# A change to a kernel

A Trainium2 kernel in raw Bass. Each change is traced through the code before it is run; then its result is given, and at the end why.

## The inputs

From the reference program:

~~~python
kernel_name = 'mk_xattn_ffn_d2_seqx_r2_98ad44'
~~~

The reference program's inputs, by name, type and shape:

~~~text
x: float32 [4, 1024, 512]
ctx_1024: float32 [4, 64, 512]
mask_BxS2_bf1: bool [4, 64]
L0_ffn_rhs: float32 [512, 512]
L1_xattn_Wq: float32 [512, 1024]
L1_xattn_Wk: float32 [512, 1024]
L1_xattn_Wv: float32 [512, 1024]
L1_xattn_Wo: float32 [1024, 512]
L1_xattn_inv_temp: float32 [16]
L1_ffn_router_w: float32 [2, 8, 512]
L1_ffn_router_b: float32 [2, 8]
L1_ffn_expert_w: float32 [2, 8, 512, 512]
L1_ffn_expert_b: float32 [2, 8, 512]
~~~

## The kernel

This version passes the check below. Parts that the changes do not touch are left out, as marked.

~~~python
import concourse.bass as bass
from concourse import mybir
from contextlib import ExitStack
P = 128
BATCH, SEQ, D = 4, 1024, 512
KV = 64
HEADS, DH = 16, 64
TOPK = 32
EXPERTS, LAYERS, CHOICES = 8, 2, 2
TOKENS = BATCH * SEQ
TILES = TOKENS // P
TPB = SEQ // P
DC = D // P
PAIRS = HEADS // 2
G = 2
GROUPS = TILES // G
GPB = GROUPS // BATCH
SLOTS = (CHOICES * TOKENS + EXPERTS * (P - 1)) // P
# ... lines 19 to 21 left out
INT8_MAX = 127.0
# ... lines 23 to 33 left out
AX = mybir.AxisListType
HELD = {}
def wait_for(eng, sem, count):
    eng.wait_ge(sem, count)
    if not isinstance(count, int):
        eng.sem_inc(HELD["waited"], 1)
def free_slot(eng, released, t, depth, per=1):
    if not isinstance(t, int) or t >= depth:
        wait_for(eng, released, (t - depth + 1) * per)
def pipeline(eng, count, stages, slots=2):
    first = min(lag for lag, _ in stages)
    last = max(lag for lag, _ in stages) + count
    cuts = {first, last}
    for lag, _ in stages:
        cuts |= {lag, lag + slots, lag + count}
    cuts = sorted(cuts)
    def window(w, place, live):
        for lag, stage in live:
            stage(w - lag, (place - lag) % slots)
    for a, b in zip(cuts, cuts[1:]):
        live = [(lag, stage) for lag, stage in stages if lag <= a < lag + count]
        looped = (b - a) // slots * slots if all(a - lag >= slots for lag, _ in live) else 0
        if looped >= 2 * slots:
            with eng.Fori(0, looped // slots) as body:
                for n in range(slots):
                    window(body * slots + (a + n), a + n, live)
            a += looped
        for w in range(a, b):
            window(w, w, live)
def build(nc, x, ctxT, ctx, mask, rhs, WqT, Wk, Wv, Wo, inv_temp, rwT, rb, ewT, eb, out):
    top = ExitStack()
    with top:
        def scope(recycle=False):
# ... lines 67 to 73 left out
            def sb(name, shape, dt=fp32):
                return stack.enter_context(nc.sbuf_tensor(name, shape, dt))
            def ps(name, shape, dt=fp32):
                return stack.enter_context(nc.psum_tensor(name, shape, dt))
            def sem(name):
                if not recycle:
                    return stack.enter_context(nc.semaphore(name))
                used.append(nc.alloc_semaphore(name))
                return used[-1]
            return stack, sb, ps, sem
        keep, sb, ps, sem = scope()
        top.enter_context(keep)
        X = sb("X", [P, TILES, D])
        ident = sb("ident", [P, P])
        identb = sb("identb", [P, P], bf16)
        mhalf = sb("mhalf", [P, G])
        maskrow = sb("maskrow", [1, BATCH, HEADS // 2, KV], bf16)
        onesrow = sb("onesrow", [1, P], bf16)
        HELD["waited"] = sem("waited")
        hidden = nc.dram_tensor("hidden", (TOKENS, D), fp32, kind="Internal").ap()
        made = nc.dram_tensor("made", (SLOTS * P, D), fp32, kind="Internal").ap()
        constants(nc, scope, ident, identb, mhalf, onesrow, maskrow, mask)
        attention, asb, _, _ = scope()
        with attention:
            KT = asb("KT", [P, PAIRS, BATCH * KV])
            VT = asb("VT", [P, PAIRS, BATCH * KV])
            kv_prep(nc, scope, KT, VT, ctxT, Wk, Wv, inv_temp)
            phase_a(nc, scope, X, x, ctxT, ctx, ident, mhalf)
            phase_b(nc, scope, X, rhs, identb, mhalf)
            phase_c(nc, scope, X, KT, VT, WqT, Wo, ident, mhalf, maskrow, onesrow)
        routing, rsb, _, _ = scope()
        with routing:
            R = Routing(rsb)
            W = rsb("expert_W", [P, EXPERTS, DC, D])
            for layer in range(LAYERS):
                route(nc, scope, R, layer, X, W, ident, mhalf, rwT, rb, ewT, hidden, made)
                experts(nc, scope, R, layer, W, ident, eb, hidden, made)
            combine(nc, scope, R, X, made, out)
def constants(nc, scope, ident, identb, mhalf, onesrow, maskrow, mask):
    stack, sb, ps, sem = scope()
    with stack:
        m8 = sb("m8", [1, BATCH, KV], u8)
# ... lines 116 to 124 left out
        def _(pool):
            pool.memset(ident[:, :], 0.0).then_inc(zeroed, 1)
            pool.memset(identb[:, :], 0.0).then_inc(zeroed, 1)
# ... lines 128 to 130 left out
            for m in (ident, identb):
# ... lines 132 to 134 left out
        def _(dve):
            dve.wait_ge(mask_in, 16)
            for n in range(HEADS // 2):
                dve.tensor_scalar(maskrow[0:1, :, n, :], m8[0:1, :, :], 1.0, -MASKED, ALU.subtract, ALU.mult)
def kv_prep(nc, scope, KT, VT, ctxT, Wk, Wv, inv_temp):
    stack, sb, ps, sem = scope()
    with stack:
        cT = sb("cT", [P, DC, BATCH * KV])
# ... lines 143 to 146 left out
        pk = ps("pk", [P, 2, 512])
        pv = ps("pv", [P, 2, 512])
# ... lines 149 to 151 left out
        it_in = sem("it_in")
        it_done = sem("it_done")
        k_mm = sem("k_mm")
        v_mm = sem("v_mm")
        k_out = sem("k_out")
        v_out = sem("v_out")
        block = stack.enter_context(nc.Block())
        @block.sync
        def _(sp):
            sp.dma_start(cT[:, :, :], ctxT.rearrange("(k p) n -> p k n", p=P)).then_inc(c_in, 16)
            sp.dma_start(wk[:, :, :], Wk.rearrange("(k p) n -> p k n", p=P)).then_inc(wk_in, 16)
            sp.dma_start(wv[:, :, :], Wv.rearrange("(k p) n -> p k n", p=P)).then_inc(wv_in, 16)
            sp.dma_start(it[:, :], inv_temp).then_inc(it_in, 16)
        @block.tensor
        def _(pe):
            pe.wait_ge(c_in, 16)
            pe.wait_ge(wk_in, 16)
            pe.wait_ge(wv_in, 16)
            for p in range(PAIRS):
                for w, acc, done, released in ((wk, pk, k_mm, k_out), (wv, pv, v_mm, v_out)):
                    free_slot(pe, released, p, 2)
                    for k in range(DC):
                        mm = pe.matmul(acc[:, p % 2, 0:BATCH * KV], w[:, k, p * P:(p + 1) * P], cT[:, k, :],
                                       start=(k == 0), stop=(k == DC - 1))
                    mm.then_inc(done, 1)
        @block.scalar
        def _(act):
            act.wait_ge(it_done, 1)
            for p in range(PAIRS):
                act.wait_ge(k_mm, p + 1)
                act.activation(KT[:, p, :], pk[:, p % 2, 0:BATCH * KV], ACT.Identity,
                               scale=it8[:, p:p + 1]).then_inc(k_out, 1)
        @block.vector
        def _(dve):
            dve.wait_ge(it_in, 16)
            dve.tensor_scalar(it8[:, :], it[:, :], DH ** -0.5, None, ALU.mult).then_inc(it_done, 1)
            for p in range(PAIRS):
                dve.wait_ge(v_mm, p + 1)
                dve.tensor_copy(VT[:, p, :], pv[:, p % 2, 0:BATCH * KV]).then_inc(v_out, 1)
def rstd_steps(pool, rstd, nmr, mv, mhalf, chain, base, done):
    pool.tensor_scalar(rstd, mv[:, :, 1], LN_EPS, None, ALU.add).then_inc(chain, 1)
    pool.tensor_scalar(nmr, mv[:, :, 0], -1.0, None, ALU.mult).then_inc(chain, 1)
    wait_for(pool, chain, base + 2)
    pool.tensor_tensor(rstd, rstd, mhalf, ALU.pow).then_inc(chain, 1)
    wait_for(pool, chain, base + 3)
    pool.tensor_tensor(nmr, nmr, rstd, ALU.mult).then_inc(done, 1)
# ... lines 198 to 222 stand in the diff
        rstd_done = sem("a_rstd_done")
        y_done = sem("a_y_done")
        yT_mm = sem("a_yT_mm")
        yT_done = sem("a_yT_done")
        s_mm = sem("a_s_mm")
        nmax_done = sem("a_nmax_done")
        p_done = sem("a_p_done")
        pT_mm = sem("a_pT_mm")
        pT_done = sem("a_pT_done")
        rZ_done = sem("a_rZ_done")
        o_mm = sem("a_o_mm")
# ... lines 234 to 253 stand in the diff
                wait_for(dve, bn_done, i + 1)
                for g in range(G):
                    last = dve.bn_aggr(mv[:, s, g, :], bn[:, s, g, :])
# ... lines 257 to 310 stand in the diff
            def transpose_y(i, s):
                wait_for(pe, y_done, i + 1)
# ... lines 313 to 358 stand in the diff
        minus_round = sb("b_minus_round", [P, 1])
        psT = ps("b_psT", [P, 2, G, DC, P], bf16)
        psO = ps("b_psO", [P, 2, G, D])
        w_in = sem("b_w_in")
        w_chain = sem("b_w_chain")
        wmax_done = sem("b_wmax_done")
        wq_done = sem("b_wq_done")
        bn_done = sem("b_bn_done")
        mv_done = sem("b_mv_done")
        chain = sem("b_chain")
        rstd_done = sem("b_rstd_done")
        y_done = sem("b_y_done")
        amax_done = sem("b_amax_done")
        sc_chain = sem("b_sc_chain")
        v_done = sem("b_v_done")
        q_done = sem("b_q_done")
        qT_mm = sem("b_qT_mm")
        qT_done = sem("b_qT_done")
        o_mm = sem("b_o_mm")
        d_done = sem("b_d_done")
        x_done = sem("b_x_done")
        block = stack.enter_context(nc.Block())
        @block.sync
        def _(sp):
            sp.dma_start(w[:, :, :], rhs.rearrange("(k p) n -> p k n", p=P)).then_inc(w_in, 16)
        @block.vector
        def _(dve):
            dve.memset(minus_round[:, :], -ROUND).then_inc(w_chain, 1)
            dve.wait_ge(w_in, 16)
            dve.tensor_reduce(wabs[:, 0, :], w[:, :, :].rearrange("p k n -> p n k"), AX.X, ALU.max,
                              apply_absolute_value=True).then_inc(w_chain, 1)
            dve.wait_ge(wmax_done, 1)
            dve.tensor_scalar(wscale[:, :], wmax[:, :], 1e-12, 1.0 / INT8_MAX, ALU.max, ALU.mult).then_inc(w_chain, 1)
            dve.wait_ge(w_chain, 3)
            dve.reciprocal(winv[:, :], wscale[:, :]).then_inc(w_chain, 1)
            dve.wait_ge(w_chain, 4)
            for k in range(DC):
                dve.tensor_tensor(w[:, k, :], w[:, k, :], winv[:, :], ALU.mult).then_inc(w_chain, 1)
            dve.wait_ge(w_chain, 4 + DC)
            dve.tensor_scalar(w[:, :, :], w[:, :, :], INT8_MAX, -INT8_MAX, ALU.min, ALU.max).then_inc(w_chain, 1)
            dve.wait_ge(w_chain, 5 + DC)
            dve.tensor_scalar(w[:, :, :], w[:, :, :], ROUND, None, ALU.add).then_inc(w_chain, 1)
# ... lines 401 to 407 stand in the diff
                wait_for(dve, bn_done, i + 1)
                for g in range(G):
                    last = dve.bn_aggr(mv[:, s, g, :], bn[:, s, g, :])
                last.then_inc(mv_done, 1)
            def quantize(i, s):
                wait_for(dve, y_done, i + 1)
# ... lines 414 to 423 stand in the diff
                    last = dve.tensor_scalar(yt, yt, inv[:, s, g:g + 1], INT8_MAX, ALU.mult, ALU.min)
                last.then_inc(sc_chain, 1)
                wait_for(dve, sc_chain, i * 4 + 4)
                dve.tensor_scalar(y[:, s, :, :], y[:, s, :, :], -INT8_MAX, ROUND, ALU.max,
                                  ALU.add).then_inc(v_done, 1)
            def rescale(i, s):
# ... lines 430 to 458 stand in the diff
                last.then_inc(y_done, 1)
# ... lines 460 to 473 stand in the diff
            def transpose_q(i, s):
                wait_for(pe, q_done, i + 1)
# ... lines 476 to 492 stand in the diff
        M = sb("c_M", [P, 2, DC, HEADS * KV])
        U = sb("c_U", [P, 2, PAIRS, D])
        wq = sb("c_wq", [P, 2, D])
        KB = sb("c_KB", [P, 2, P])
        VB = sb("c_VB", [P, 2, P])
        wo = sb("c_wo", [P, 2, D])
        bn = sb("c_bn", [P, 2, 1, 6])
        mv = sb("c_mv", [P, 2, 1, 2])
        rstd = sb("c_rstd", [P, 2, 1])
        nmr = sb("c_nmr", [P, 2, 1])
        y = sb("c_y", [P, D])
        yT = sb("c_yT", [P, 2, DC, P])
        S = sb("c_S", [P, 2, HEADS, KV])
        W = sb("c_W", [P, HEADS, KV])
        top8 = sb("c_top8", [P, 4, HEADS, 8])
        nmax = sb("c_nmax", [P, HEADS])
        E = sb("c_E", [P, 2, HEADS, KV])
        Z = sb("c_Z", [P, HEADS])
        kept = sb("c_kept", [P, HEADS])
        den = sb("c_den", [P, HEADS])
        rden = sb("c_rden", [P, HEADS])
        aT = sb("c_aT", [P, PAIRS, P])
        psY = ps("c_psY", [P, DC, P])
        psS = ps("c_psS", [P, HEADS, KV])
        psA = ps("c_psA", [P, PAIRS, P])
        psO = ps("c_psO", [P, D])
        psM = ps("c_psM", [P, DC, P])
        psU = ps("c_psU", [P, D])
        wq_in = sem("c_wq_in")
        wo_in = sem("c_wo_in")
        blocks_zero = sem("c_blocks_zero")
        kb_done = sem("c_kb_done")
        vb_done = sem("c_vb_done")
        m_mm = sem("c_m_mm")
        m_done = sem("c_m_done")
        u_mm = sem("c_u_mm")
        u_done = sem("c_u_done")
        bn_done = sem("c_bn_done")
        mv_done = sem("c_mv_done")
        chain = sem("c_chain")
        rstd_done = sem("c_rstd_done")
        y_done = sem("c_y_done")
        yT_mm = sem("c_yT_mm")
        yT_done = sem("c_yT_done")
        s_mm = sem("c_s_mm")
        s_done = sem("c_s_done")
        topk = sem("c_topk")
        nmax_done = sem("c_nmax_done")
# ... lines 541 to 548 left out
        o_mm = sem("c_o_mm")
        x_done = sem("c_x_done")
# ... lines 551 to 556 left out
        def _(sp):
            def load_wq(u, s):
                free_slot(sp, m_mm, u, 2)
                sp.dma_start(wq[:, s, :], WqT[bass.ds((u % PAIRS) * P, P), :]).then_inc(wq_in, 16)
                wait_for(sp, wq_in, (u + 1) * 16)
            def load_wo(u, s):
                free_slot(sp, u_mm, u, 2)
                sp.dma_start(wo[:, s, :], Wo[bass.ds((u % PAIRS) * P, P), :]).then_inc(wo_in, 16)
                wait_for(sp, wo_in, (u + 1) * 16)
            pipeline(sp, PREPS, [(-8, load_wq), (-5, load_wo)])
        @block.vector
        def _(dve):
            def stats(t, s):
                free_slot(dve, rstd_done, t, 2)
                dve.bn_stats(bn[:, s, 0, :], X[:, t, :]).then_inc(bn_done, 1)
                wait_for(dve, bn_done, t + 1)
                dve.bn_aggr(mv[:, s, 0, :], bn[:, s, 0, :]).then_inc(mv_done, 1)
            def residual(t, s):
                wait_for(dve, o_mm, t + 1)
                dve.tensor_tensor(X[:, t, :], psO[:, :], X[:, t, :], ALU.add).then_inc(x_done, 1)
            def select(t, s):
                wait_for(dve, s_done, t + 1)
                free_slot(dve, nmax_done, t, 1)
                for r in range(ROUNDS):
                    if r:
                        for h in range(HEADS):
                            if h % HALF == 0:
                                wait_for(dve, topk, t * STEPS + 4 * r - 3 + h // HALF)
                            last = dve.match_replace(W[:, h, :], top8[:, r - 1, h, :],
                                                     (S[:, s, h, :] if r == 1 else W[:, h, :]), TAKEN)
                            if h % HALF == HALF - 1:
                                last.then_inc(topk, 1)
                    for h in range(HEADS):
                        if r and h % HALF == 0:
                            wait_for(dve, topk, t * STEPS + 4 * r - 1 + h // HALF)
                        last = dve.max(top8[:, r, h, :], (W[:, h, :] if r else S[:, s, h, :]))
                        if h % HALF == HALF - 1:
                            last.then_inc(topk, 1)
            def keep_top(t, s):
                wait_for(dve, e_done, t + 1)
                free_slot(dve, den_done, t, 1)
                for h in range(HEADS):
# ... lines 599 to 601 left out
                    last = dve.scalar_tensor_tensor(e, S[:, s, h, :], top8[:, ROUNDS - 1, h, 7:8], e,
                                                    ALU.is_ge, ALU.mult, accum_out=kept[:, h:h + 1])
                last.then_inc(kept_done, 1)
            def inverse(t, s):
                wait_for(dve, den_done, t + 1)
                free_slot(dve, a_done, t, 1)
                dve.reciprocal(rden[:, :], den[:, :]).then_inc(rden_done, 1)
            pipeline(dve, TILES, [(0, stats), (3, select), (4, inverse), (6, residual), (3, keep_top)])
        @block.gpsimd
        def _(pool):
            def rstds(t, s):
                wait_for(pool, mv_done, t + 1)
                free_slot(pool, y_done, t, 2)
                rstd_steps(pool, rstd[:, s, :], nmr[:, s, :], mv[:, s, :, :], mhalf[:, 0:1],
                           chain, t * 3, rstd_done)
            def negate_max(t, s):
                wait_for(pool, topk, t * STEPS + 2)
                free_slot(pool, e_done, t, 1)
                pool.tensor_scalar(nmax[:, :], top8[:, 0, :, 0], -1.0, None, ALU.mult).then_inc(nmax_done, 1)
            def denominator(t, s):
                wait_for(pool, kept_done, t + 1)
                free_slot(pool, rden_done, t, 1)
                pool.tensor_scalar(den[:, :], Z[:, :], NORM_EPS, None, ALU.mult).then_inc(den_chain, 1)
                wait_for(pool, den_chain, t + 1)
                pool.tensor_tensor(den[:, :], den[:, :], kept[:, :], ALU.add).then_inc(den_done, 1)
            def normalize(t, s):
                wait_for(pool, rden_done, t + 1)
                e = E[:, s, :, :]
                pool.tensor_tensor(e, e, rden[:, :].unsqueeze(2).to_broadcast([P, HEADS, KV]), ALU.mult).then_inc(a_done, 1)
            pool.memset(KB[:, :, :], 0.0).then_inc(blocks_zero, 1)
            pool.memset(VB[:, :, :], 0.0).then_inc(blocks_zero, 1)
            pipeline(pool, TILES, [(0, rstds), (3, negate_max), (4, normalize), (3, denominator)])
        @block.scalar
        def _(act):
            def norm(t, s):
                wait_for(act, rstd_done, t + 1)
                free_slot(act, yT_mm, t, 1)
                act.activation(y[:, :], X[:, t, :], ACT.Identity, bias=nmr[:, s, :],
                               scale=rstd[:, s, :]).then_inc(y_done, 1)
            def copy_yT(t, s):
                wait_for(act, yT_mm, t + 1)
                free_slot(act, s_mm, t, 2)
                act.activation(yT[:, s, :, :], psY[:, :, :], ACT.Copy).then_inc(yT_done, 1)
            def copy_M(u, s):
                wait_for(act, m_mm, u + 1)
                act.activation(M[:, (u // PAIRS) % 2, :, bass.ds((u % PAIRS) * P, P)], psM[:, :, :],
                               ACT.Copy).then_inc(m_done, 1)
            def copy_U(u, s):
                wait_for(act, u_mm, u + 1)
                act.activation(U[:, (u // PAIRS) % 2, u % PAIRS, :], psU[:, :], ACT.Copy).then_inc(u_done, 1)
            def exps(t, s):
                wait_for(act, nmax_done, t + 1)
                free_slot(act, den_done, t, 1)
                free_slot(act, aT_mm, t, 2)
                for h in range(HEADS):
                    last = act.activation(E[:, s, h, :], S[:, s, h, :], ACT.Exp, bias=nmax[:, h:h + 1],
                                          accum_out=Z[:, h:h + 1])
                last.then_inc(e_done, 1)
            def copy_aT(t, s):
                wait_for(act, aT_mm, t + 1)
                free_slot(act, o_mm, t, 1)
                act.activation(aT[:, :, :], psA[:, :, :], ACT.Copy).then_inc(aT_done, 1)
            def copy_S(t, s):
                wait_for(act, s_mm, t + 1)
                free_slot(act, kept_done, t, 2)
                act.activation(S[:, s, :, :], psS[:, :, :], ACT.Copy).then_inc(s_done, 1)
            def spread(u, s, T, B, used, done):
                free_slot(act, used, u, 2)
                for h in range(2):
                    at = slice(h * DH, (h + 1) * DH)
                    last = act.activation(B[at, s, at], T[at, u % PAIRS, bass.ds((u // PAIRS) * KV, KV)],
                                          ACT.Copy)
# ... lines 674 to 679 left out
            pipeline(act, TILES, [(5, copy_aT), (-8, spread_K), (-5, spread_V), (1, norm), (3, exps), (2, copy_S),
                                  (1, copy_yT), (-7, copy_M), (-4, copy_U)])
        @block.tensor
        def _(pe):
            def scores(t, s):
                wait_for(pe, yT_done, t + 1)
                wait_for(pe, m_done, (t // TPB) * PAIRS + PAIRS)
                free_slot(pe, s_done, t, 1)
                for n in range(2):
                    half = psS[:, n * HALF:(n + 1) * HALF, :]
                    pe.matmul(half, onesrow[:, :], maskrow[:, t // TPB, :, :], start=True, stop=False)
                    for k in range(DC):
                        mm = pe.matmul(half, yT[:, s, k, :], M[:, (t // TPB) % 2, k, n * 512:(n + 1) * 512],
                                       start=False, stop=(k == DC - 1))
                mm.then_inc(s_mm, 1)
            def make_M(u, s):
# ... lines 696 to 698 left out
                for k in range(DC):
                    mm = pe.matmul(psM[:, k, :], wq[:, s, k * P:(k + 1) * P], KB[:, s, :], start=True, stop=True)
                mm.then_inc(m_mm, 1)
# ... lines 702 to 707 left out
            def transpose_y(t, s):
                wait_for(pe, y_done, t + 1)
                free_slot(pe, yT_done, t, 1)
                for k in range(DC):
                    mm = pe.transpose(psY[:, k, :], y[:, k * P:(k + 1) * P], ident[:, :])
                mm.then_inc(yT_mm, 1)
            def transpose_a(t, s):
# ... lines 715 to 717 left out
                for n in range(PAIRS):
                    mm = pe.transpose(psA[:, n, :], a[:, n * P:(n + 1) * P], ident[:, :])
                mm.then_inc(aT_mm, 1)
            def values(t, s):
                wait_for(pe, aT_done, t + 1)
                wait_for(pe, u_done, (t // TPB) * PAIRS + PAIRS)
                free_slot(pe, x_done, t, 1)
                for n in range(PAIRS):
                    mm = pe.matmul(psO[:, :], aT[:, n, :], U[:, (t // TPB) % 2, n, :],
                                   start=(n == 0), stop=(n == PAIRS - 1))
                mm.then_inc(o_mm, 1)
            pipeline(pe, TILES, [(5, transpose_a), (2, scores), (5, values), (1, transpose_y), (-7, make_M),
# ... lines 730 to 743 left out
def gather_rows(pool, done, R, t, s, idx, picked, rows, made):
    pool.tensor_copy(idx[:, s, :, :], R.pos[:, bass.ds(t * G, G), :]).then_inc(picked, 1)
    wait_for(pool, picked, t + 1)
    for g in range(G):
        for c in range(CHOICES):
            pool.indirect_dma_start(rows[:, s, g, c, :], None, made,
                                    bass.IndirectOffsetOnAxis(ap=idx[:, s, g, c:c + 1], axis=0)).then_inc(done[s], 16)
def route(nc, scope, R, layer, X, W, ident, mhalf, rwT, rb, ewT, hidden, made):
    stack, sb, ps, sem = scope(recycle=True)
    with stack:
        L = f"r{layer}_"
        DEEP = 4
# ... lines 756 to 760 left out
        rows = sb(L + "rows", [P, DEEP, G, CHOICES, D])
# ... lines 762 to 786 left out
        psT = ps(L + "psT", [P, 2, G, DC, P])
        psL = ps(L + "psL", [P, 512])
        psR = ps(L + "psR", [P, 512])
        psN = ps(L + "psN", [P, 512])
        psI = ps(L + "psI", [P, 512])
# ... lines 792 to 808 left out
        if layer == 0:
            bn = sb(L + "bn", [P, DEEP, G, 6])
            mv = sb(L + "mv", [P, DEEP, G, 2])
            rstd = sb(L + "rstd", [P, DEEP, G])
            nmr = sb(L + "nmr", [P, DEEP, G])
# ... lines 814 to 816 left out
            rstd_done = sem(L + "rstd_done")
# ... lines 818 to 823 left out
        def free_rows(eng, i, s):
            free_slot(eng, hT_mm, i, DEEP)
            if not isinstance(i, int) or i >= DEEP:
                wait_for(eng, h_out[s], (i // DEEP) * 16)
        @block.sync
        def _(sp):
            sp.dma_start(rw[:, :, :], rwT[layer].rearrange("(k p) e -> p k e", p=P)).then_inc(w_in, 16)
            sp.dma_start(rbr[:, :], rb[layer:layer + 1, :]).then_inc(w_in, 16)
            def store_h(i, s):
                wait_for(sp, h_done, i + 1)
                sp.dma_start(hv[:, bass.ds(i * G, G), :], h[:, s, :, :]).then_inc(h_out[s], 16)
            for e in range(EXPERTS):
                sp.dma_start(W[:, e, :, :], ewT[layer, e].rearrange("(k p) n -> p k n", p=P)).then_inc(W_in[e], 16)
            pipeline(sp, GROUPS, [(0, store_h)], DEEP)
            for n in range(DEEP):
                sp.wait_ge(h_out[n], GROUPS // DEEP * 16)
# ... lines 840 to 842 left out
        def _(dve):
            def stats(i, s):
                free_slot(dve, rstd_done, i, DEEP)
                for g in range(G):
                    last = dve.bn_stats(bn[:, s, g, :], X[:, i * G + g, :])
                last.then_inc(bn_done, 1)
                wait_for(dve, bn_done, i + 1)
                for g in range(G):
                    last = dve.bn_aggr(mv[:, s, g, :], bn[:, s, g, :])
                last.then_inc(mv_done, 1)
            def add_outputs(i, s):
                wait_for(dve, rows_in[s], (i // DEEP + 1) * (G * CHOICES * 16))
                dve.tensor_tensor(h[:, s, :, :], rows[:, s, :, 0, :], rows[:, s, :, 1, :], ALU.add).then_inc(h_done, 1)
            def spread(values, shape, axis):
                return values.unsqueeze(axis).to_broadcast(shape)
            dve.memset(one[:, :], 1.0).then_inc(c, 1)
            pipeline(dve, GROUPS, [(0, stats if layer == 0 else add_outputs)], DEEP)
            dve.wait_ge(l_mm, GROUPS)
# ... lines 861 to 877 left out
            dve.tensor_tensor(chosen[:, :, :], hot[:, :, 0, :], hot[:, :, 1, :], ALU.add).then_inc(chosen_done, 1)
# ... lines 879 to 881 left out
            dve.tensor_tensor_scan(upto[:, :, :].rearrange("p e t -> p (e t)"),
                                   R.follows[:, :, :].rearrange("p e t -> p (e t)"),
                                   perm[:, :, :].rearrange("p e t -> p (e t)"), 0.0, ALU.mult, ALU.add).then_inc(c, 1)
            dve.wait_ge(c, 3)
            dve.tensor_scalar(n_pad[:, :], upto[:, :, TILES - 1], float(P - 1), None, ALU.add).then_inc(c, 1)
# ... lines 887 to 892 left out
            dve.tensor_tensor_scan(ends[:, :], one[:, :], filled[:, :], 0.0, ALU.mult, ALU.add).then_inc(c, 1)
# ... lines 894 to 899 left out
            dve.tensor_tensor(perm[:, :, :], perm[:, :, :], spread(starts[:, :], [P, EXPERTS, TILES], 2),
                              ALU.add).then_inc(c, 1)
            dve.wait_ge(c, 11)
            dve.tensor_tensor(row[:, :, :], RW, perm[:, :, :].rearrange("p e t -> p t e"), ALU.add).then_inc(c, 1)
            dve.wait_ge(c, 12)
            for n in range(CHOICES):
                dve.tensor_tensor(hot[:, :, n, :], hot[:, :, n, :], row[:, :, :], ALU.mult).then_inc(c, 1)
            dve.wait_ge(c, 12 + CHOICES)
            dve.tensor_reduce(rowf[:, :], hot[:, :, :, :].rearrange("p t c e -> p (t c) e"), AX.X, ALU.add).then_inc(c, 1)
# ... lines 909 to 918 left out
            for n in range(CHUNKS):
                free_slot(dve, i_mm, n, 2)
                for i in range(CHUNK):
                    at = n * CHUNK + i
                    dve.tensor_scalar(lane_hot[:, n % 2, i, :], R.lane[:, :], lane_f[:, at:at + 1], None, ALU.is_equal)
                    last = dve.tensor_scalar(slot_tok[:, n % 2, i, :], R.first[:, :], tile_f[:, at:at + 1],
                                             R.token[:, at // CHOICES:at // CHOICES + 1], ALU.is_equal, ALU.mult)
                last.then_inc(slot_done, 1)
            dve.tensor_reduce(npast[:, :], past[:, :, :], AX.X, ALU.add).then_inc(c, 1)
# ... lines 928 to 930 left out
            dve.tensor_scalar(R.tokens[:, :], psI[:, 0:SLOTS], float(TOKEN_ZERO), None, ALU.add)
        @block.gpsimd
        def _(pool):
# ... lines 934 to 945 left out
            def rstds(i, s):
                wait_for(pool, mv_done, i + 1)
                free_slot(pool, h_done, i, DEEP)
                rstd_steps(pool, rstd[:, s, :], nmr[:, s, :], mv[:, s, :, :], mhalf[:, 0:G], chain, i * 3, rstd_done)
# ... lines 950 to 952 left out
            pipeline(pool, GROUPS, [(0, rstds if layer == 0 else fetch)], DEEP)
        @block.scalar
        def _(act):
            def norm(i, s):
                wait_for(act, rstd_done, i + 1)
                free_rows(act, i, s)
                for g in range(G):
                    last = act.activation(h[:, s, g, :], X[:, i * G + g, :], ACT.Identity,
                                          bias=nmr[:, s, g:g + 1], scale=rstd[:, s, g:g + 1])
                last.then_inc(h_done, 1)
            def copy_hT(i, s):
                wait_for(act, hT_mm, i + 1)
                free_slot(act, l_mm, i, 2)
                act.activation(hT[:, s % 2, :, :, :], psT[:, s % 2, :, :, :], ACT.Copy).then_inc(hT_done, 1)
            pipeline(act, GROUPS, [(1, norm), (2, copy_hT)] if layer == 0 else [(0, copy_hT)], DEEP)
        @block.tensor
        def _(pe):
# ... lines 970 to 972 left out
            def transpose_h(i, s):
                wait_for(pe, h_done, i + 1)
                free_slot(pe, hT_done, i, 2)
                for g in range(G):
                    for k in range(DC):
                        mm = pe.transpose(psT[:, s % 2, g, k, :], h[:, s, g, k * P:(k + 1) * P], ident[:, :])
                mm.then_inc(hT_mm, 1)
            def logit(i, s):
                wait_for(pe, hT_done, i + 1)
                for g in range(G):
                    at = psL[:, bass.ds((i * G + g) * EXPERTS, EXPERTS)]
                    pe.matmul(at, R.ones1[:, :], rbr[:, :], start=True, stop=False)
                    for k in range(DC):
                        mm = pe.matmul(at, hT[:, s % 2, g, k, :], rw[:, k, :], start=False, stop=(k == DC - 1))
                mm.then_inc(l_mm, 1)
            pipeline(pe, GROUPS, [(0, transpose_h), (1, logit)], DEEP)
# ... lines 989 to 992 left out
            for n in range(CHUNKS):
                pe.wait_ge(slot_done, n + 1)
                for i in range(CHUNK):
                    mm = pe.matmul(psI[:, 0:SLOTS], lane_hot[:, n % 2, i, :], slot_tok[:, n % 2, i, :],
                                   start=(n == 0 and i == 0), stop=(n == CHUNKS - 1 and i == CHUNK - 1))
                mm.then_inc(i_mm, 1)
def experts(nc, scope, R, layer, W, ident, eb, hidden, made):
    stack, sb, ps, sem = scope(recycle=True)
    with stack:
        L = f"e{layer}_"
        DEEP = 4
        bias = sb(L + "bias", [P, EXPERTS, D])
        idx = sb(L + "idx", [P, DEEP], u32)
        rows = sb(L + "rows", [P, DEEP, D])
        rT = sb(L + "rT", [P, 2, DC, P])
        y = sb(L + "y", [P, DEEP, D])
        psT = ps(L + "psT", [P, 2, DC, P])
        psO = ps(L + "psO", [P, 2, D])
# ... lines 1011 to 1015 left out
        o_mm = sem(L + "o_mm")
        y_done = sem(L + "y_done")
# ... lines 1018 to 1020 left out
        def _(sp):
            sp.dma_start(bias[:, :, :], eb[layer:layer + 1, :, :].to_broadcast([P, EXPERTS, D])).then_inc(bias_in, 16)
            slot = made.rearrange("(t p) d -> t p d", p=P)
            def store(t, s):
                wait_for(sp, y_done, t + 1)
                sp.dma_start(slot[bass.ds(t, 1), :, :].rearrange("o p d -> (o p) d"), y[:, s, :]).then_inc(y_out[s], 16)
            pipeline(sp, SLOTS, [(0, store)], DEEP)
# ... lines 1028 to 1030 left out
        def _(dve):
            dve.wait_ge(bias_in, 16)
            def add_bias(t, s):
                e = dve.value_load(R.expert_of[0:1, bass.ds(t, 1)], min_val=0, max_val=EXPERTS - 1)
                wait_for(dve, o_mm, t + 1)
                if not isinstance(t, int) or t >= DEEP:
                    wait_for(dve, y_out[s], (t // DEEP) * 16)
                dve.tensor_tensor(y[:, s, :], psO[:, s % 2, :], bias[:, bass.ds(e, 1), :].rearrange("p o d -> p (o d)"),
                                  ALU.add).then_inc(y_done, 1)
            pipeline(dve, SLOTS, [(0, add_bias)], DEEP)
        @block.gpsimd
        def _(pool):
            def fetch(t, s):
                free_slot(pool, rT_mm, t, DEEP)
                pool.tensor_copy(idx[:, s:s + 1], R.tokens[:, bass.ds(t, 1)]).then_inc(picked, 1)
                wait_for(pool, picked, t + 1)
                pool.indirect_dma_start(rows[:, s, :], None, hidden,
                                        bass.IndirectOffsetOnAxis(ap=idx[:, s:s + 1], axis=0)).then_inc(rows_in[s], 16)
            pipeline(pool, SLOTS, [(0, fetch)], DEEP)
        @block.scalar
        def _(act):
            def copy_rT(t, s):
                wait_for(act, rT_mm, t + 1)
                free_slot(act, o_mm, t, 2)
                act.activation(rT[:, s % 2, :, :], psT[:, s % 2, :, :], ACT.Copy).then_inc(rT_done, 1)
            pipeline(act, SLOTS, [(0, copy_rT)], DEEP)
        @block.tensor
        def _(pe):
            def transpose_rows(t, s):
                wait_for(pe, rows_in[s], (t // DEEP + 1) * 16)
                free_slot(pe, rT_done, t, 2)
                for k in range(DC):
                    mm = pe.transpose(psT[:, s % 2, k, :], rows[:, s, k * P:(k + 1) * P], ident[:, :])
                mm.then_inc(rT_mm, 1)
            def product(t, s):
                e = pe.value_load(R.expert_of[0:1, bass.ds(t, 1)], min_val=0, max_val=EXPERTS - 1)
                wait_for(pe, rT_done, t + 1)
                free_slot(pe, y_done, t, 2)
                for k in range(DC):
                    mm = pe.matmul(psO[:, s % 2, :], rT[:, s % 2, k, :],
                                   W[:, bass.ds(e, 1), k, :].rearrange("p o d -> p (o d)"),
                                   start=(k == 0), stop=(k == DC - 1))
                mm.then_inc(o_mm, 1)
            pipeline(pe, SLOTS, [(0, transpose_rows), (1, product)], DEEP)
def combine(nc, scope, R, X, made, out):
    stack, sb, ps, sem = scope()
    with stack:
        DEEP = 4
        idx = sb("o_idx", [P, DEEP, G, CHOICES], u32)
        rows = sb("o_rows", [P, DEEP, G, CHOICES, D])
# ... lines 1081 to 1083 left out
        y_done = sem("o_y_done")
# ... lines 1085 to 1088 left out
        def _(pool):
            def fetch(i, s):
                if not isinstance(i, int) or i >= DEEP:
                    wait_for(pool, y_out[s], (i // DEEP) * 16)
                gather_rows(pool, rows_in, R, i, s, idx, picked, rows, made)
            pipeline(pool, GROUPS, [(0, fetch)], DEEP)
        @block.vector
        def _(dve):
            def add(i, s):
                wait_for(dve, rows_in[s], (i // DEEP + 1) * (G * CHOICES * 16))
                y = rows[:, s, :, 0, :]
                dve.tensor_tensor(y, y, rows[:, s, :, 1, :], ALU.add).then_inc(sum_done, 1)
                wait_for(dve, sum_done, i + 1)
                dve.tensor_tensor(y, y, X[:, bass.ds(i * G, G), :], ALU.add).then_inc(y_done, 1)
            pipeline(dve, GROUPS, [(0, add)], DEEP)
        @block.sync
        def _(sp):
            def store(i, s):
                wait_for(sp, y_done, i + 1)
                sp.dma_start(ov[:, bass.ds(i * G, G), :], rows[:, s, :, 0, :]).then_inc(y_out[s], 16)
            pipeline(sp, GROUPS, [(0, store)], DEEP)
            for n in range(DEEP):
                sp.wait_ge(y_out[n], GROUPS // DEEP * 16)
# ... lines 1112 to 1143 left out
~~~

## The check

Each version is built for the chip and then run in the instruction-level simulator with its race detector on. The run must end, and the outputs must be finite and agree with the reference within bounds. A version can fail by a data race, a semaphore race, a deadlock, NaN or inf, wrong values, a read of memory that it has not written, or a refusal by the build. The simulator fills memory that was never written with NaN and refuses most reads of bytes that still belong to an earlier tile. The race detector takes semaphore waits and drains, with what follows from them, as order. Queue order serves between TensorE's matmuls and transposes, except in the row-tile case below; on another engine it does not order a compute instruction's write after an earlier compute instruction's read, whatever the distance. It also counts as data races, when nothing orders them, two engines on one PSUM bank and 32-partition quadrant, reads included; two matmuls from different row tiles of one tiling mode into one bank and quadrant; and two Pool instructions in which different Q7 cores both read or both write the same 16 partitions, the cores being counted from each operand's start partition. A wait on an engine's compute instruction covers its earlier compute instructions. Most reads of SBUF or PSUM bytes last written under another tensor's name are refused, padding included.

## Change 1, to the kernel above

~~~diff
--- before.py
+++ after.py
@@ -198,25 +198,26 @@
 def phase_a(nc, scope, X, x, ctxT, ctx, ident, mhalf):
     stack, sb, ps, sem = scope()
     with stack:
+        DEEP = 4
         cT = sb("a_cT", [P, DC, BATCH * KV])
         cn = sb("a_cn", [KV, BATCH, D])
-        bn = sb("a_bn", [P, 2, G, 6])
-        mv = sb("a_mv", [P, 2, G, 2])
-        rstd = sb("a_rstd", [P, 2, G])
-        nmr = sb("a_nmr", [P, 2, G])
+        bn = sb("a_bn", [P, DEEP, G, 6])
+        mv = sb("a_mv", [P, DEEP, G, 2])
+        rstd = sb("a_rstd", [P, DEEP, G])
+        nmr = sb("a_nmr", [P, DEEP, G])
         y = sb("a_y", [P, 2, G, D])
         yT = sb("a_yT", [P, 2, G, DC, P])
-        nmax = sb("a_nmax", [P, 2, G])
-        probs = sb("a_probs", [P, 2, G, KV])
-        Z = sb("a_Z", [P, 2, G])
-        rZ = sb("a_rZ", [P, 2, G])
-        pT = sb("a_pT", [KV, 2, G, P])
+        nmax = sb("a_nmax", [P, DEEP, G])
+        probs = sb("a_probs", [P, DEEP, G, KV])
+        Z = sb("a_Z", [P, DEEP, G])
+        rZ = sb("a_rZ", [P, DEEP, G])
+        pT = sb("a_pT", [KV, DEEP, G, P])
         psT = ps("a_psT", [P, G, DC, P])
         psS = ps("a_psS", [P, 512])
         psP = ps("a_psP", [P, 512])
-        psO = ps("a_psO", [P, G, D])
+        psO = ps("a_psO", [P, 2, G, D])
         c_in = sem("a_c_in")
-        x_in = sem("a_x_in")
+        x_in = [sem(f"a_x_in{n}") for n in range(DEEP)]
         bn_done = sem("a_bn_done")
         mv_done = sem("a_mv_done")
         chain = sem("a_chain")
@@ -234,20 +235,22 @@
         x_done = sem("a_x_done")
         block = stack.enter_context(nc.Block())
         xv = x.rearrange("(t p) d -> p t d", p=P)
-        S = psS[:, 0:G * KV].rearrange("p (g s) -> p g s", g=G)
-        PT = psP[0:KV, 0:G * P].rearrange("p (g s) -> p g s", g=G)
+        S = psS[:, 0:DEEP * G * KV].rearrange("p (n g s) -> p n g s", n=DEEP, g=G)
+        PT = psP[0:KV, 0:2 * G * P].rearrange("p (n g s) -> p n g s", n=2, g=G)
         @block.sync
         def _(sp):
             sp.dma_start(cT[:, :, :], ctxT.rearrange("(k p) n -> p k n", p=P)).then_inc(c_in, 16)
             sp.dma_start(cn[:, :, :], ctx.rearrange("(b s) d -> s b d", b=BATCH)).then_inc(c_in, 16)
-            with sp.Fori(0, GROUPS) as i:
-                sp.dma_start(X[:, bass.ds(i * G, G), :], xv[:, bass.ds(i * G, G), :]).then_inc(x_in, 16)
-                wait_for(sp, x_in, (i + 1) * 16)
+            def load(i, s):
+                if not isinstance(i, int) or i >= DEEP:
+                    wait_for(sp, x_in[s], (i // DEEP) * 16)
+                sp.dma_start(X[:, bass.ds(i * G, G), :], xv[:, bass.ds(i * G, G), :]).then_inc(x_in[s], 16)
+            pipeline(sp, GROUPS, [(0, load)], DEEP)
         @block.vector
         def _(dve):
             def stats(i, s):
-                wait_for(dve, x_in, (i + 1) * 16)
-                free_slot(dve, rstd_done, i, 2)
+                wait_for(dve, x_in[s], (i // DEEP + 1) * 16)
+                free_slot(dve, rstd_done, i, DEEP)
                 for g in range(G):
                     last = dve.bn_stats(bn[:, s, g, :], X[:, i * G + g, :])
                 last.then_inc(bn_done, 1)
@@ -257,54 +260,54 @@
                 last.then_inc(mv_done, 1)
             def row_max(i, s):
                 wait_for(dve, s_mm, i + 1)
-                free_slot(dve, p_done, i, 2)
-                dve.tensor_reduce(nmax[:, s, :], S, AX.X, ALU.max, negate=True).then_inc(nmax_done, 1)
+                free_slot(dve, p_done, i, DEEP)
+                dve.tensor_reduce(nmax[:, s, :], S[:, s, :, :], AX.X, ALU.max, negate=True).then_inc(nmax_done, 1)
             def inverse(i, s):
                 wait_for(dve, p_done, i + 1)
-                free_slot(dve, x_done, i, 2)
+                free_slot(dve, x_done, i, DEEP)
                 dve.reciprocal(rZ[:, s, :], Z[:, s, :]).then_inc(rZ_done, 1)
             def residual(i, s):
                 wait_for(dve, o_mm, i + 1)
                 wait_for(dve, rZ_done, i + 1)
                 for g in range(G):
                     xt = X[:, i * G + g, :]
-                    last = dve.scalar_tensor_tensor(xt, psO[:, g, :], rZ[:, s, g:g + 1], xt, ALU.mult, ALU.add)
+                    last = dve.scalar_tensor_tensor(xt, psO[:, s % 2, g, :], rZ[:, s, g:g + 1], xt, ALU.mult, ALU.add)
                 last.then_inc(x_done, 1)
-            pipeline(dve, GROUPS, [(0, stats), (2, row_max), (2, inverse), (3, residual)])
+            pipeline(dve, GROUPS, [(4, row_max), (0, stats), (7, residual), (5, inverse)], DEEP)
         @block.gpsimd
         def _(pool):
             def rstds(i, s):
                 wait_for(pool, mv_done, i + 1)
-                free_slot(pool, y_done, i, 2)
+                free_slot(pool, y_done, i, DEEP)
                 rstd_steps(pool, rstd[:, s, :], nmr[:, s, :], mv[:, s, :, :], mhalf[:, 0:G],
                            chain, i * 3, rstd_done)
-            pipeline(pool, GROUPS, [(0, rstds)])
+            pipeline(pool, GROUPS, [(0, rstds)], DEEP)
         @block.scalar
         def _(act):
             def norm(i, s):
                 wait_for(act, rstd_done, i + 1)
                 free_slot(act, yT_mm, i, 2)
                 for g in range(G):
-                    last = act.activation(y[:, s, g, :], X[:, i * G + g, :], ACT.Identity,
+                    last = act.activation(y[:, s % 2, g, :], X[:, i * G + g, :], ACT.Identity,
                                           bias=nmr[:, s, g:g + 1], scale=rstd[:, s, g:g + 1])
                 last.then_inc(y_done, 1)
             def copy_yT(i, s):
                 wait_for(act, yT_mm, i + 1)
                 free_slot(act, s_mm, i, 2)
-                act.activation(yT[:, s, :, :, :], psT[:, :, :, :], ACT.Copy).then_inc(yT_done, 1)
+                act.activation(yT[:, s % 2, :, :, :], psT[:, :, :, :], ACT.Copy).then_inc(yT_done, 1)
             def exps(i, s):
                 wait_for(act, nmax_done, i + 1)
-                free_slot(act, pT_mm, i, 2)
-                free_slot(act, rZ_done, i, 2)
-                for g in range(G):
-                    last = act.activation(probs[:, s, g, :], S[:, g, :], ACT.Exp, bias=nmax[:, s, g:g + 1],
+                free_slot(act, pT_mm, i, DEEP)
+                free_slot(act, rZ_done, i, DEEP)
+                for g in range(G):
+                    last = act.activation(probs[:, s, g, :], S[:, s, g, :], ACT.Exp, bias=nmax[:, s, g:g + 1],
                                           accum_out=Z[:, s, g:g + 1])
                 last.then_inc(p_done, 1)
             def copy_pT(i, s):
                 wait_for(act, pT_mm, i + 1)
-                free_slot(act, o_mm, i, 2)
-                act.activation(pT[:, s, :, :], PT, ACT.Copy).then_inc(pT_done, 1)
-            pipeline(act, GROUPS, [(0, norm), (1, copy_yT), (2, exps), (2, copy_pT)])
+                free_slot(act, o_mm, i, DEEP)
+                act.activation(pT[:, s, :, :], PT[:, s % 2, :, :], ACT.Copy).then_inc(pT_done, 1)
+            pipeline(act, GROUPS, [(1, norm), (2, copy_yT), (4, exps), (5, copy_pT)], DEEP)
         @block.tensor
         def _(pe):
             pe.wait_ge(c_in, 32)
@@ -313,46 +316,47 @@
                 free_slot(pe, yT_done, i, 1)
                 for g in range(G):
                     for k in range(DC):
-                        mm = pe.transpose(psT[:, g, k, :], y[:, s, g, k * P:(k + 1) * P], ident[:, :])
+                        mm = pe.transpose(psT[:, g, k, :], y[:, s % 2, g, k * P:(k + 1) * P], ident[:, :])
                 mm.then_inc(yT_mm, 1)
             def scores(i, s):
                 wait_for(pe, yT_done, i + 1)
-                free_slot(pe, p_done, i, 1)
+                free_slot(pe, p_done, i, DEEP)
                 for g in range(G):
                     for k in range(DC):
-                        mm = pe.matmul(S[:, g, :], yT[:, s, g, k, :],
+                        mm = pe.matmul(S[:, s, g, :], yT[:, s % 2, g, k, :],
                                        cT[:, k, bass.ds((i // GPB) * KV, KV)], start=(k == 0), stop=(k == DC - 1))
                 mm.then_inc(s_mm, 1)
             def transpose_p(i, s):
                 wait_for(pe, p_done, i + 1)
-                free_slot(pe, pT_done, i, 1)
-                for g in range(G):
-                    mm = pe.transpose(PT[:, g, :], probs[:, s, g, :], ident[:, :])
+                free_slot(pe, pT_done, i, 2)
+                for g in range(G):
+                    mm = pe.transpose(PT[:, s % 2, g, :], probs[:, s, g, :], ident[:, :])
                 mm.then_inc(pT_mm, 1)
             def values(i, s):
                 wait_for(pe, pT_done, i + 1)
-                free_slot(pe, x_done, i, 1)
-                for g in range(G):
-                    mm = pe.matmul(psO[:, g, :], pT[:, s, g, :], cn[:, i // GPB, :], start=True, stop=True)
+                free_slot(pe, x_done, i, 2)
+                for g in range(G):
+                    mm = pe.matmul(psO[:, s % 2, g, :], pT[:, s, g, :], cn[:, i // GPB, :], start=True, stop=True)
                 mm.then_inc(o_mm, 1)
-            pipeline(pe, GROUPS, [(0, transpose_y), (1, scores), (2, transpose_p), (2, values)])
+            pipeline(pe, GROUPS, [(2, transpose_y), (5, transpose_p), (3, scores), (6, values)], DEEP)
 def phase_b(nc, scope, X, rhs, identb, mhalf):
     stack, sb, ps, sem = scope()
     with stack:
+        DEEP = 4
         w = sb("b_w", [P, DC, D])
         wabs = sb("b_wabs", [P, DC, D])
         wmax = sb("b_wmax", [P, D])
         wscale = sb("b_wscale", [P, D])
         winv = sb("b_winv", [P, D])
         wq = sb("b_wq", [P, DC, D], bf16)
-        bn = sb("b_bn", [P, 2, G, 6])
-        mv = sb("b_mv", [P, 2, G, 2])
-        rstd = sb("b_rstd", [P, 2, G])
-        nmr = sb("b_nmr", [P, 2, G])
-        y = sb("b_y", [P, 2, G, D])
-        amax = sb("b_amax", [P, 2, G])
-        scale = sb("b_scale", [P, 4, G])
-        inv = sb("b_inv", [P, 2, G])
+        bn = sb("b_bn", [P, DEEP, G, 6])
+        mv = sb("b_mv", [P, DEEP, G, 2])
+        rstd = sb("b_rstd", [P, DEEP, G])
+        nmr = sb("b_nmr", [P, DEEP, G])
+        y = sb("b_y", [P, DEEP, G, D])
+        amax = sb("b_amax", [P, DEEP, G])
+        scale = sb("b_scale", [P, 2 * DEEP, G])
+        inv = sb("b_inv", [P, DEEP, G])
         q = sb("b_q", [P, 2, G, D], bf16)
         qT = sb("b_qT", [P, 2, G, DC, P], bf16)
         delta = sb("b_delta", [P, 2, G, D])
@@ -401,7 +405,7 @@
             dve.wait_ge(w_chain, 6 + DC)
             dve.tensor_scalar(wq[:, :, :], w[:, :, :], -ROUND, None, ALU.add).then_inc(wq_done, 1)
             def stats(i, s):
-                free_slot(dve, rstd_done, i, 2)
+                free_slot(dve, rstd_done, i, DEEP)
                 for g in range(G):
                     last = dve.bn_stats(bn[:, s, g, :], X[:, i * G + g, :])
                 last.then_inc(bn_done, 1)
@@ -414,10 +418,10 @@
                 dve.tensor_reduce(amax[:, s, :], y[:, s, :, :], AX.X, ALU.max,
                                   apply_absolute_value=True).then_inc(sc_chain, 1)
                 wait_for(dve, sc_chain, i * 4 + 1)
-                dve.tensor_scalar(scale[:, i % 4, :], amax[:, s, :], 1e-12, 1.0 / INT8_MAX, ALU.max,
+                dve.tensor_scalar(scale[:, i % (2 * DEEP), :], amax[:, s, :], 1e-12, 1.0 / INT8_MAX, ALU.max,
                                   ALU.mult).then_inc(sc_chain, 1)
                 wait_for(dve, sc_chain, i * 4 + 2)
-                dve.reciprocal(inv[:, s, :], scale[:, i % 4, :]).then_inc(sc_chain, 1)
+                dve.reciprocal(inv[:, s, :], scale[:, i % (2 * DEEP), :]).then_inc(sc_chain, 1)
                 wait_for(dve, sc_chain, i * 4 + 3)
                 for g in range(G):
                     yt = y[:, s, g, :]
@@ -430,29 +434,29 @@
                 wait_for(dve, o_mm, i + 1)
                 free_slot(dve, x_done, i, 2)
                 for g in range(G):
-                    last = dve.scalar_tensor_tensor(delta[:, s, g, :], psO[:, s, g, :],
-                                                    scale[:, i % 4, g:g + 1], wscale[:, :], ALU.mult, ALU.mult)
+                    last = dve.scalar_tensor_tensor(delta[:, s % 2, g, :], psO[:, s % 2, g, :],
+                                                    scale[:, i % (2 * DEEP), g:g + 1], wscale[:, :], ALU.mult, ALU.mult)
                 last.then_inc(d_done, 1)
-            pipeline(dve, GROUPS, [(0, stats), (1, quantize), (3, rescale)])
+            pipeline(dve, GROUPS, [(5, rescale), (2, quantize), (0, stats)], DEEP)
         @block.gpsimd
         def _(pool):
             pool.wait_ge(w_chain, 2)
             pool.partition_all_reduce(wmax[:, :], wabs[:, 0, :], P, bass.bass_isa.ReduceOp.max).then_inc(wmax_done, 1)
             def rstds(i, s):
                 wait_for(pool, mv_done, i + 1)
-                free_slot(pool, y_done, i, 2)
+                free_slot(pool, y_done, i, DEEP)
                 rstd_steps(pool, rstd[:, s, :], nmr[:, s, :], mv[:, s, :, :], mhalf[:, 0:G],
                            chain, i * 3, rstd_done)
             def residual(i, s):
                 wait_for(pool, d_done, i + 1)
                 xt = X[:, bass.ds(i * G, G), :]
-                pool.tensor_tensor(xt, delta[:, s, :, :], xt, ALU.add).then_inc(x_done, 1)
-            pipeline(pool, GROUPS, [(0, rstds), (4, residual)])
+                pool.tensor_tensor(xt, delta[:, s % 2, :, :], xt, ALU.add).then_inc(x_done, 1)
+            pipeline(pool, GROUPS, [(0, rstds), (6, residual)], DEEP)
         @block.scalar
         def _(act):
             def norm(i, s):
                 wait_for(act, rstd_done, i + 1)
-                free_slot(act, q_done, i, 2)
+                free_slot(act, q_done, i, DEEP)
                 for g in range(G):
                     last = act.activation(y[:, s, g, :], X[:, i * G + g, :], ACT.Identity,
                                           bias=nmr[:, s, g:g + 1], scale=rstd[:, s, g:g + 1])
@@ -460,14 +464,14 @@
             def unround(i, s):
                 wait_for(act, v_done, i + 1)
                 free_slot(act, qT_mm, i, 2)
-                act.activation(q[:, s, :, :], y[:, s, :, :], ACT.Identity,
+                act.activation(q[:, s % 2, :, :], y[:, s, :, :], ACT.Identity,
                                bias=minus_round[:, :]).then_inc(q_done, 1)
             def copy_qT(i, s):
                 wait_for(act, qT_mm, i + 1)
                 free_slot(act, o_mm, i, 2)
-                act.activation(qT[:, s, :, :, :], psT[:, s, :, :, :], ACT.Copy).then_inc(qT_done, 1)
+                act.activation(qT[:, s % 2, :, :, :], psT[:, s % 2, :, :, :], ACT.Copy).then_inc(qT_done, 1)
             act.wait_ge(w_chain, 1)
-            pipeline(act, GROUPS, [(0, norm), (2, copy_qT), (1, unround)])
+            pipeline(act, GROUPS, [(1, norm), (4, copy_qT), (3, unround)], DEEP)
         @block.tensor
         def _(pe):
             pe.wait_ge(wq_done, 1)
@@ -476,17 +480,17 @@
                 free_slot(pe, qT_done, i, 2)
                 for g in range(G):
                     for k in range(DC):
-                        mm = pe.transpose(psT[:, s, g, k, :], q[:, s, g, k * P:(k + 1) * P], identb[:, :])
+                        mm = pe.transpose(psT[:, s % 2, g, k, :], q[:, s % 2, g, k * P:(k + 1) * P], identb[:, :])
                 mm.then_inc(qT_mm, 1)
             def product(i, s):
                 wait_for(pe, qT_done, i + 1)
                 free_slot(pe, d_done, i, 2)
                 for g in range(G):
                     for k in range(DC):
-                        mm = pe.matmul(psO[:, s, g, :], qT[:, s, g, k, :], wq[:, k, :],
+                        mm = pe.matmul(psO[:, s % 2, g, :], qT[:, s % 2, g, k, :], wq[:, k, :],
                                        start=(k == 0), stop=(k == DC - 1))
                 mm.then_inc(o_mm, 1)
-            pipeline(pe, GROUPS, [(1, transpose_q), (2, product)])
+            pipeline(pe, GROUPS, [(4, transpose_q), (4, product)], DEEP)
 def phase_c(nc, scope, X, KT, VT, WqT, Wo, ident, mhalf, maskrow, onesrow):
     stack, sb, ps, sem = scope()
     with stack:
~~~

### Trace

1. The diff, in order.
   - phase_a buffers: bn, mv, rstd, nmr, nmax, probs, Z, rZ and pT go from 2 to DEEP = 4 slots; y and yT keep 2; psO gains a second slot.
   - phase_a semaphores: x_in becomes four.
   - phase_a views: S becomes [P, 4, 2, 64] over psS, and PT [64, 2, 2, 128] over psP.
   - phase_a sync: the Fori load becomes a pipelined load with per-slot waits.
   - phase_a stages: new lags on DVE, ACT and PE, with deeper free_slot counts.
   - phase_b: bn, mv, rstd, nmr, y, amax and inv get 4 slots and scale 8; q, qT, delta, psT and psO are indexed by s % 2; lags are new.

2. Slots. GROUPS = 16. pipeline gives `(place - lag) % slots`, and the loop body advances by 4, so s = i % 4 in loop and unrolled code alike. Then s % 2 = i % 2. For i = 0, 5, 15, s is 0, 1, 3 and s % 2 is 0, 1, 1. In phase_b `i % (2 * DEEP)` takes 8 values, matching the 8 slots of scale. Indices agree.

3. Loads. load(i) waits `(i // DEEP) * 16` on x_in[s] before issuing. For i = 4 it waits for 16 on x_in[0], so load 0 has fully landed. stats(5) waits x_in[1] >= 32, which only load(1) and load(5) can supply, and load(5) was issued after load(1) landed. The Trainium skill's DMA page warns that two DMAs in flight on one semaphore can fill each other's count. Here only one per `x_in` semaphore is ever in flight.

4. PSUM capacity in phase_a. psT is 2*4*128*4 = 4096 bytes, 2 banks. psS and psP are 2048 bytes, 1 bank each. psO is 2*2*512*4 = 8192 bytes, 4 banks. The total is 8 banks of 8, so it fits. SBUF growth is small: the largest is phase_b y, 8 KiB more.

5. Deadlock in phase_a? In window w DVE runs row_max(w-4), stats(w), residual(w-7), inverse(w-5); ACT runs norm(w-1), copy_yT(w-2), exps(w-4), copy_pT(w-5); PE runs transpose_y(w-2), transpose_p(w-5), scores(w-3), values(w-6). At w = 8: row_max(4) needs scores(4), PE window 7. exps(4) needs row_max(4), first on DVE in this window. transpose_y(6) needs norm(6), window 7. copy_yT(6) needs transpose_y(6), first on PE. scores(5) needs copy_yT(5), window 7, and p_done 2. values(2) needs copy_pT(2), window 7, and x_done 1. copy_pT(3) needs transpose_p(3), same window, whose p_done(3) came in window 7. residual(1) needs values(1), window 7. Every need lies in an earlier window or earlier in this one, so no cycle.

6. Bank of S. S covers `psS[:, 0:DEEP * G * KV]` = 4*2*64 = 512 fp32 columns, all of one bank, with a slot being 128 columns. Before, scores had `free_slot(pe, p_done, i, 1)`, so scores(i+1) waited for exps(i), the last reader of the bank. Now it is `free_slot(pe, p_done, i, DEEP)`: scores(i+1) waits for p_done >= i - 2, that is exps(i-3). Question: does another wait hold scores(i+1) away from row_max(i), which reads the same bank?

7. First trips. scores(0) runs in PE window 3 and raises s_mm to 1. DVE row_max(0) waits s_mm >= 1 and reads psS columns 0 to 127. In window 4 PE runs transpose_y(2) (waits y_done 3 and yT_done 2), then scores(1) (waits yT_done 2, with no free_slot since 1 < 4). These depend on norm(2) and copy_yT(1), both on ACT ahead of exps(0). norm(2) depends on rstds(2) and stats(2), which DVE issues in window 2 ahead of row_max(0). None depends on row_max(0). So scores(1) may write columns 128 to 255 while row_max(0) reads columns 0 to 127: same bank, all four quadrants, two engines, no order.

8. Middle trip, i = 8. Before scores(9), in window 12, PE has waited through transpose_p(7) for p_done >= 8, covering exps(7) and row_max(7). values(5), in window 11, waits pT_done 6. y_done 11, needed by transpose_y(10), is from norm(10), whose rstds(10) follows stats(10) in DVE window 10. row_max(8) stands in DVE window 12 and is covered by none of these. exps(8) reads the bank too and is equally unordered with scores(9). The Trainium skill's PSUM page states that accesses by two engines to one bank and quadrant collide even on disjoint columns. The open question of step 6 therefore ends in a conflict.

9. Bank of PT. The view takes 2*2*128 = 512 columns, again one bank, with two slots in it. transpose_p(1) waits p_done >= 2 and has no free_slot at i = 1. On ACT in window 5, exps(1) comes before copy_pT(0), so p_done 2 does not cover copy_pT(0). PE in window 6 reaches transpose_p(1) after values(-), absent, and scores(2), whose yT_done 3 also precedes copy_pT(0). transpose_p(1) can write psP while copy_pT(0) reads it, on partitions 0 to 63. A second conflict of the same kind.

10. The other PSUM buffers. A psO slot in phase_a is 2 banks, so s % 2 separates banks, and x_done with depth 2 frees them. psT still uses depth 1 on yT_done. In phase_b a psT slot is 2*4*128*2 = 2048 bytes, one bank, and a psO slot is two, with depth-2 waits.

11. phase_b in brief. ACT orders norm(w-1), copy_qT(w-4), unround(w-3); PE orders transpose_q(w-4), product(w-4). transpose_q needs unround(w-4) from window w-1, so no cycle. scale(i) is overwritten by quantize(i+8), in window i+10. DVE's rescale(i+3), in window i+8, already waited x_done(i+1), which follows d_done for rescale(i). y is refilled by norm(i+4) after q_done(i). These close.

12. Weighing. Slots, loads, capacity and progress hold. The fault is that scores(i+1) on TensorE shares psS's single bank with row_max(i) and exps(i) while no wait orders them, and PT repeats it. Being a missing order, it stands on every run from group 0 onward. Values on disjoint columns would be right in themselves, so the forecast is a refusal by the race detector over a PSUM bank conflict.

Verdict before the run: it fails with a data race (chance of passing: 4 in 100).

### Result

The version failed with a data race.

~~~text
PsumBankConflict: PSUM bank conflict (core 0): DVE READ(a_psS) and the earlier PE WRITE(a_psS) both use PSUM bank 2, partitions 0-31, and nothing orders them: the earlier instruction is PE instruction #102 and engine DVE is only synchronized with PE instructions through #88.
Prior Instruction I-1071 :  PE Matmult out=[dt.float32@a_psS_set+192:[[512, 128], [1, 64]]] in=[dt.float32@a_cT_set+256:[[1024, 128], [1, 64]], dt.float32@a_yT_set+1664:[[2048, 128], [1, 128]]] start_tensor_calc=False stop_tensor_calc=False tile_size=(128, 128) tile_position=(0, 0) 
Current Instruction I-363 : DVE TensorReduce wait:S[a_s_mm]>=1 out=[dt.float32@a_nmax_set:[[8, 128], [1, 2]]] in=[dt.float32@a_psS_set:[[512, 128], [64, 2], [1, 64]]] op=AluOpType.max axis=AxisListType.X negate=True  update:S[a_nmax_done]++1
~~~

## Trying a fix

Steps 6 to 8 found it: DVE's row_max(0) is the a_psS read in bank 2, and PE #102 is scores(1), writing from column 192, its g = 1 half. PE's p_done wait needs depth 1. Step 9's psP conflict needs pT_done depth 1; both views fill one bank.

~~~diff
--- before.py
+++ after.py
@@ -321,5 +321,5 @@
             def scores(i, s):
                 wait_for(pe, yT_done, i + 1)
-                free_slot(pe, p_done, i, DEEP)
+                free_slot(pe, p_done, i, 1)
                 for g in range(G):
                     for k in range(DC):
@@ -329,5 +329,5 @@
             def transpose_p(i, s):
                 wait_for(pe, p_done, i + 1)
-                free_slot(pe, pT_done, i, 2)
+                free_slot(pe, pT_done, i, 1)
                 for g in range(G):
                     mm = pe.transpose(PT[:, s % 2, g, :], probs[:, s, g, :], ident[:, :])
~~~

scores(i) now follows exps(i-1), and through nmax_done row_max(i-1); transpose_p(i) follows copy_pT(i-1). The new risk is a cycle. In window i+3, exps(i-1) needs only row_max(i-1) and transpose_y(i+1), which PE issues before scores(i); copy_pT(i-1) stands one window before transpose_p(i). No cycle results, and PSUM stays at eight banks. What remains is a hidden fault in left-out lines or in phase_b. Chance of passing: 92 in 100.

The patched version passed the check.

The run confirms that both depths stand without a deadlock and that the reported conflict is gone; the patched version was not run on a chip. The two hunks ran together, so the `psP` one is not proven alone. The patch cures the fault. It gives up letting `scores` and `transpose_p` run ahead of the readers within their banks: the extra column slots of `psS` and `psP` stay but buy no overlap.

## Why change 1 failed

The deciding rule is that TensorE and another engine may not access one PSUM bank and 32-partition quadrant unordered, even at disjoint columns; it is in the message and on the Trainium skill's PSUM page. Before the change, one slot with `free_slot(pe, p_done, i, 1)` protected `psS`. That page measured PSUM_COLLISION and wrong read data, so a chip would be harmed where the accesses overlap; this kernel was not run on one.

The trace in hindsight. Steps 6 and 7 decided it, and the message names exactly step 7's pair.

One statement is false for a chip, in step 12: "Values on disjoint columns would be right in themselves". The PSUM page says colliding reads mostly return wrong data, also at disjoint columns of a bank.

Step 9's second fault, `transpose_p(1)` against `copy_pT(0)` on `psP`, is likewise sound by the code, but the failing run stopped before reporting it. The patched version mends it in the same try, with `pT_done` at depth 1, so no run showed it alone.

The patched version ran to its end and passed. That bears out the progress argument of step 5, with even tighter waits on `scores` and `transpose_p`, and the phase_b checks of step 11, whose lines the patch left as they were. No deciding step rested on left-out lines.

To carry over. When a PSUM tile gets more slots and its free wait is relaxed to that depth, check that no two slots share a 2 KiB bank and 32-partition quadrant, or that another wait still orders the engines there; slots that are only columns of one bank otherwise let a TensorE write meet another engine's read.
